# A change to a kernel

A Trainium2 kernel in raw Bass. Each change is traced through the code before it is run; then its result is given, and at the end why.

## The inputs

From the reference program:

~~~python
kernel_name = 'mk_decoder_preln_d1_seqx_r8_83f4bb'
~~~

The reference program's inputs, by name, type and shape:

~~~text
x: float32 [64, 64, 128]
ctx_768: float32 [64, 64, 96]
L0_attn_key: float32 [4, 256, 128]
L0_attn_value: float32 [4, 256, 128]
L0_attn_in_proj_weight: float32 [384, 128]
L0_attn_out_proj_weight: float32 [128, 128]
L0_xattn_Wq: float32 [128, 128]
L0_xattn_bq: float32 [128]
L0_xattn_Wk: float32 [96, 128]
L0_xattn_bk: float32 [128]
L0_xattn_Wv: float32 [96, 128]
L0_xattn_bv: float32 [128]
L0_xattn_W1: float32 [128, 256]
L0_xattn_b1: float32 [256]
L0_xattn_W2: float32 [256, 128]
L0_xattn_b2: float32 [128]
L0_ffn_wq: float32 [128, 128]
L0_ffn_wk: float32 [128, 128]
L0_ffn_wv: float32 [128, 128]
L0_ffn_wo: float32 [128, 128]
L0_ffn_w_router: float32 [128, 8]
L0_ffn_wg: float32 [8, 128, 384]
L0_ffn_wu: float32 [8, 128, 384]
L0_ffn_wd: float32 [8, 384, 128]
L0_ffn_g1: float32 [128]
L0_ffn_g2: float32 [128]
~~~

## The kernel

This version passes the check below. Parts that the changes do not touch are left out, as marked.

~~~python
from contextlib import ExitStack
import numpy as np
import concourse.bass as bass
from concourse import mybir
F32 = mybir.dt.float32
BF16 = mybir.dt.bfloat16
I32 = mybir.dt.int32
ALU = mybir.AluOpType
ACT = mybir.ActivationFunctionType
AX = mybir.AxisListType
P = 128
BATCH, SEQ, E, CE = 64, 64, 128, 96
HEADS, D = 16, 8
TOKENS = BATCH * SEQ
TILE, SUB = 512, 4
TILES = TOKENS // TILE
SUBS = TOKENS // P
EXPERTS, HIDDEN = 8, 384
HC = HIDDEN // P
FF = 256
W_GATE, W_UP, W_DOWN = 0, HIDDEN, 2 * HIDDEN
W_ALL = W_DOWN + HC * E
USED = (2 * TOKENS + EXPERTS * (P - 1)) // P
BLOCKS = USED + 1
UNROLL = 8
DUMMIES = USED - 2 * TOKENS // P
REGION = 2 * TOKENS // P
REGION_BITS = 6
assert REGION == 1 << REGION_BITS and REGION > TOKENS // P
TILES_A = 5
FULL = (2 * TILES_A * TILE - EXPERTS * (P - 1) + P - 1) // P
COVERED = (2 * TILES_A * TILE + EXPERTS * (P - 1)) // P
SEGMENTS = 2 * EXPERTS
ROW = E + 2
HELD = 4
SCALE = float(D) ** -0.5
VW = HEADS * (D + 1)
HALF = HEADS // 2
SLOTS = 4
GROUPS = HEADS // SLOTS
ROWS = P // GROUPS
QUARTER = P // 4
BANKS = 4
C_ID, C_ROT, C_LOW, C_COS, C_SIN, C_MASK, C_IOTA, C_BLK = 0, 128, 256, 384, 448, 512, 576, 584
C_ROW = C_BLK + BLOCKS
C_PAD = C_ROW + 2 * SUBS
C_NEXT = C_PAD + EXPERTS + DUMMIES
C_ALL = C_NEXT + SEGMENTS
N_FIRST_LOADS, N_LOADS = 3, 18
MOVED = 2 * SUB * 16
SCALED_FROM = 10
def slot_row(c):
    h, d = divmod(c, D)
    return h // SLOTS * ROWS + d * SLOTS + h % SLOTS
def by_slot(w):
    return w.rearrange("p (g k d) -> p g d k", g=GROUPS, d=D)
def in_slots(w):
    return w.rearrange("p (g d k) -> p g d k", g=GROUPS, d=D)
def constants():
    c = np.zeros((P, C_ALL), np.float32)
    c[:, C_ID:C_ID + P] = np.eye(P)
    half = D // 2
    for o in range(P):
        d = o % D
        if d < half:
            c[slot_row(o + half), C_ROT + slot_row(o)] = -1.0
        else:
            c[slot_row(o - half), C_ROT + slot_row(o)] = 1.0
    c[:, C_LOW:C_LOW + P] = np.triu(np.ones((P, P)), 1)
    inv = 1.0 / 10000.0 ** (np.arange(0, D, 2, dtype=np.float32) / D)
    freqs = np.einsum("i,j->ij", np.arange(SEQ, dtype=np.float32), inv)
    emb = np.concatenate([freqs, freqs], axis=-1)
    c[:, C_COS:C_COS + SEQ] = np.tile(np.repeat(np.cos(emb).T, SLOTS, axis=0), (GROUPS, 1))
    c[:, C_SIN:C_SIN + SEQ] = np.tile(np.repeat(np.sin(emb).T, SLOTS, axis=0), (GROUPS, 1))
    q, k = np.arange(P)[:, None] % SEQ, np.arange(SEQ)[None, :]
    c[:, C_MASK:C_MASK + SEQ] = np.where(k > q, -1e30, 0.0)
    c[:, C_IOTA:C_IOTA + EXPERTS] = np.arange(EXPERTS)
    c[:, C_BLK:C_BLK + BLOCKS] = np.arange(BLOCKS)
    p, sub = np.arange(P)[:, None], np.arange(SUBS)[None, :]
    for k in range(2):
        c[:, C_ROW + k * SUBS:C_ROW + (k + 1) * SUBS] = k * TOKENS + p * SUBS + sub
    c[:, C_NEXT:C_NEXT + SEGMENTS] = REGION
    c[:, C_NEXT + EXPERTS - 1] = REGION - EXPERTS * REGION
    c[:, C_PAD:C_PAD + EXPERTS + DUMMIES] = 2 * TOKENS + P * np.arange(EXPERTS + DUMMIES)[None, :] + p
    return c
SELF, CROSS, ROTARY = range(3)
KINDS = 3
JOBS = sorted(((t, k) for t in range(TILES) for k in range(KINDS)), key=lambda x: 3 * x[0] + 10 * x[1])
N_JOBS = len(JOBS)
TILE_OF, KIND_OF = [t for t, _ in JOBS], [k for _, k in JOBS]
JOB_OF = {x: n for n, x in enumerate(JOBS)}
DISTANCE = 4
assert all(JOB_OF[t, k + 1] - JOB_OF[t, k] >= DISTANCE for t in range(TILES) for k in range(KINDS - 1))
STEPS = {
    2: {SELF: (((), ("st",)), ((), ("ap",)), ((), ("xT",)), (("k",), ())),
        CROSS: (((), ("st",)), ((), ("ap", "cT")), ((), ("k",)), ((), ("xT",))),
        ROTARY: (((), ("st",)), ((), ("ap",)), ((), ("xT",)), (("k",), ("kr", "ap3")))},
    1: {SELF: ((("q",), ("v",)), ((), ()), ((), ()), ((), ())),
        CROSS: ((("q",), ("v",)), ((), ()), ((), ()), ((), ())),
        ROTARY: ((("q",), ("qr",)), ((), ("v",)), ((), ()), ((), ()))},
    -1: {SELF: (((), ()), (("oT",), ("wo",)), ((), ()), ((), ())),
         CROSS: (((), ()), (("oT",), ("h0",)), (("h1",), ()), (("ff",), ())),
         ROTARY: (((), ()), (("oT",), ("wo", "st2")), ((), ("ap2",)), ((), ("hT",)))},
    -2: {SELF: (((), ()), ((), ()), ((), ()), ((), ())),
         CROSS: (((), ()), ((), ()), ((), ()), ((), ())),
         ROTARY: (((), ("lg",)), (("c0",), ("c1", "c2")), ((), ("rk",)), (("pl",), ("s0",)))},
    -3: {SELF: (((), ()), ((), ()), ((), ()), ((), ())),
         CROSS: (((), ()), ((), ()), ((), ()), ((), ())),
         ROTARY: ((("s1",), ("s2",)), (("s3",), ()), ((), ()), ((), ()))},
}
MOVES = ("s0", "s1", "s2", "s3")
CHOICE = ("c0", "c1", "c2")
TABLES_A, TABLES_B = ("ta0", "ta1", "ta2"), ("tb0", "tb1", "tb2", "tb3", "tb4")
NOT_ON_PE = ("st", "ap", "ap3", "st2", "ap2", "pl") + CHOICE + MOVES + TABLES_A + TABLES_B
def steps_at(n, p, place):
    for away in (-3, -2, -1, 1, 2):
        if 0 <= n + away < N_JOBS and not (away == -2 and n == N_JOBS - 1 and p > 0):
            for name in STEPS[away][KIND_OF[n + away]][p][place]:
                yield name, n + away
    if n == N_JOBS - 1 and place == 1 and p < len(TABLES_A):
        yield TABLES_A[p], n
def first_steps():
    for name in ("st", "ap", "xT", "k", "q", "v"):
        yield name, 0
    for name in ("st", "ap", "xT", "k"):
        yield name, 1
LAST = N_JOBS - 1
TAIL = (
    (("oT", LAST),),
    (("c0", LAST - 2), ("wo", LAST)),
    (("c1", LAST - 2), ("st2", LAST)),
    (("c2", LAST - 2),),
    (("rk", LAST - 2),),
    (("pl", LAST - 2), ("lg", LAST - 1)),
    (("s0", LAST - 2), ("c0", LAST - 1)),
    (("s1", LAST - 2), ("c1", LAST - 1)),
    (("s2", LAST - 2), ("c2", LAST - 1)),
    (("s3", LAST - 2), ("rk", LAST - 1)),
    (("ap2", LAST), ("pl", LAST - 1)),
    (("s0", LAST - 1), ("hT", LAST)),
    (("s1", LAST - 1), ("lg", LAST)),
    (("s2", LAST - 1), ("c0", LAST)),
    (("s3", LAST - 1), ("c1", LAST)),
    (("c2", LAST),),
    (("rk", LAST),),
    (("pl", LAST),),
    (("s0", LAST), ("tb0", LAST)),
    (("s1", LAST), ("tb1", LAST)),
    (("s2", LAST), ("tb2", LAST)),
    (("s3", LAST), ("tb3", LAST)),
    (("tb4", LAST),),
)
def tail_steps(j):
    return TAIL[j + 1] if j + 1 < len(TAIL) else ()
def walk(steps, scores, shift, attend, exps):
    for n in range(N_JOBS):
        for p in range(SUB):
            following = (n, p + 1) if p < SUB - 1 else (n + 1, 0)
            if following[0] < N_JOBS:
                scores(*following)
                shift(*following)
            steps(steps_at(n, p, 0))
            if p > 0:
                attend(n, p - 1)
            elif n > 0:
                attend(n - 1, SUB - 1)
            exps(n, p)
            steps(steps_at(n, p, 1))
    attend(N_JOBS - 1, SUB - 1)
X_BANK, TAIL_BANK, Y_BANKS = 0, 1, (2, 3)
class Use:
    def __init__(self, c, bank, turn):
        self.c, self.bank, self.turn = c, bank, turn
    def filled(self):
        return self.c + 1
    def drained(self):
        return self.turn + 1
def count_uses():
    uses, norms = {}, {}
    turns = [0] * BANKS
    def new(key, bank=None):
        bank = len(uses) % BANKS if bank is None else bank
        uses[key] = Use(len(uses), bank, turns[bank])
        turns[bank] += 1
    def steps(items, bank=None):
        for name, n in items:
            if name in ("st", "st2"):
                norms[name, n] = len(norms) + 1
            if name not in NOT_ON_PE:
                new((name, n), bank)
    def exps(n, p):
        for g in range(2):
            new(("tr", n, p, g))
    steps(first_steps())
    walk(steps, lambda n, p: None, lambda n, p: None, lambda n, p: new(("att", n, p)), exps)
    held = list(turns)
    for j in range(-1, len(TAIL) - 1):
        steps(tail_steps(j), TAIL_BANK)
    return uses, norms, held
USES, NORMS, TURNS = count_uses()
THIRDS = {m: 0 for m in range(-1, len(NORMS) + 1)}
for (name, n), m in NORMS.items():
    if name == "st" and KIND_OF[n] == ROTARY:
        THIRDS[m] = TILE_OF[n] + 1
def wait(eng, sem, value):
    if value > 0:
        eng.wait_ge(sem, value)
def build(nc, a, out):
    with ExitStack() as ctx:
        _build(nc, ctx, a, out)
def _build(nc, ctx, a, out):
    def sb(name, shape, dt=F32):
        return ctx.enter_context(nc.sbuf_tensor(name, shape, dt))
    def sem(name):
        return ctx.enter_context(nc.semaphore(name))
    const = sb("const", [P, C_ALL])
    ident = const[:, C_ID:C_ID + P]
    identb = sb("identb", [P, P], BF16)
    maskb = sb("maskb", [P, SEQ], BF16)
    w_given = sb("w_given", [P, 4, P])
    w_given_f = sb("w_given_f", [P, 2, P])
    w_turned = sb("w_turned", [P, 2, P])
    w_a = sb("w_a", [P, 4, P])
    w_x = sb("w_x", [P, 3, P])
    w1 = sb("w1", [P, FF])
    w2 = sb("w2", [P, 2, P])
    w_f = sb("w_f", [P, 6, P])
    w_r = sb("w_r", [P, EXPERTS])
    cols = sb("cols", [P, 8])
    bias_qk = sb("bias_qk", [P, 2])
    w_xqk = sb("w_xqk", [P, 2, P])
    ident_slots = sb("ident_slots", [P, P])
    b2 = sb("b2", [P, E])
    w_exp = sb("w_exp", [P, EXPERTS, W_ALL])
    small = sb("small", [P, 16])
    fres = [sb(f"fres{r}", [P, SUB, E]) for r in range(4)]
    cin = [sb(f"cin{r}", [P, SUB, CE]) for r in range(2)]
    xh = sb("xh", [P, SUB, E])
    moved = [sb(f"moved{r}", [P, 2, SUB, ROW]) for r in range(2)]
    hn = [moved[r][:, 0, :, 0:E] for r in range(2)]
    hres = sb("hres", [P, SUB, E])
    stats = sb("stats", [P, SUB, 6])
    mv = [sb(f"mv{r}", [P, SUB, 2]) for r in range(2)]
    rstd = [sb(f"rstd{r}", [P, SUB]) for r in range(2)]
    rboth = [sb(f"rboth{r}", [P, SUB]) for r in range(2)]
    shift = [sb(f"shift{r}", [P, 2, SUB]) for r in range(2)]
    pt = sb("pt", [P, 4, SUB])
    xT = sb("xT", [P, TILE])
    cT = sb("cT", [CE, TILE])
    oT = sb("oT", [P, TILE])
    h1T = sb("h1T", [P, 2, TILE])
    hT = sb("hT", [P, TILE])
    qT = [sb(f"qT{r}", [P, TILE]) for r in range(2)]
    kS = [sb(f"kS{r}", [P, TILE]) for r in range(2)]
    room = [sb(f"room{r}", [P, HEADS * TILE]) for r in range(2)]
    xs = [room[0][:, HALF * TILE + t * TILE:HALF * TILE + (t + 1) * TILE].rearrange("p (s e) -> p s e", s=SUB)
          for t in range(TILES)]
    rope = room[1][:, HALF * TILE:(HALF + 4) * TILE].rearrange("p (k t) -> p k t", k=4)
    kbd = [room[r][:, 0:SLOTS * TILE].rearrange("p (h t) -> p h t", h=SLOTS) for r in range(2)]
    vbd = [sb(f"vbd{r}", [P, 2 * SUB * VW]) for r in range(2)]
    shifted = [sb(f"shifted{r}", [P, HEADS, SEQ]) for r in range(2)]
    probsT = [sb(f"probsT{r}", [P, HEADS // 2, P]) for r in range(2)]
    rmax = [sb(f"rmax{r}", [P, HEADS]) for r in range(2)]
    rden = [sb(f"rden{r}", [P, HEADS]) for r in range(2)]
    att = [sb(f"att{r}", [P, SUB, E]) for r in range(2)]
    ones = sb("ones", [P, P])
    warm = sb("warm", [P, 1])
    logits = sb("logits", [P, SUB, EXPERTS])
    top = sb("top", [P, SUB, EXPERTS])
    other = sb("other", [P, 2, SUB, EXPERTS])
    keyed = sb("keyed", [P, 2, SUB, EXPERTS])
    first_at = sb("first_at", [P, 2, SUB])
    chosen = sb("chosen", [P, 2, SUB, EXPERTS])
    sel = sb("sel", [P, SUB, EXPERTS])
    carried = sb("carried", [P, SUB + 1, EXPERTS])
    at_expert = sb("at_expert", [P, 2, SUB, EXPERTS])
    pos_f = sb("pos_f", [P, 2, SUB])
    pos_i = [sb(f"pos_i{r}", [P, 2, SUB], I32) for r in range(2)]
    gap, w1st, wsum = [sb(name, [P, SUB]) for name in ("gap", "w1st", "wsum")]
    region_at = sb("region_at", [P, EXPERTS])
    rank = sb("rank", [P, SUB + 1, EXPERTS])
    pad_at = sb("pad_at", [1, EXPERTS], I32)
    counts_i = sb("counts_i", [1, EXPERTS], I32)
    blocks_i = sb("blocks_i", [1, EXPERTS], I32)
    floors = sb("floors", [1, EXPERTS])
    marks = sb("marks", [1, 3, EXPERTS])
    marks_all = marks[:].rearrange("o k e -> o (k e)")
    done_a, covered, total = [marks[:, k, :] for k in range(3)]
    ended = sb("ended", [1, EXPERTS])
    jump = sb("jump", [1, SEGMENTS])
    ends = [sb(f"ends{k}", [1, SEGMENTS]) for k in range(2)]
    expert_at = sb("expert_at", [1, BLOCKS], I32)
# ... lines 293 to 298 left out
    def spare_pair(at, n):
        return [spare[:, at + r * n:at + (r + 1) * n] for r in range(2)]
    xb_at = SLOTS * TILE
    held_at = [xb_at + UNROLL * ROW, 6 * SLOTS * TILE // 2, 6 * SLOTS * TILE // 2 + W_DOWN, UNROLL * P]
# ... lines 303 to 312 left out
    moved_dram = nc.dram_tensor("moved_dram", [(EXPERTS * REGION + DUMMIES) * P, ROW], F32).ap()
    y_dram = nc.dram_tensor("y_dram", [2 * TOKENS + (EXPERTS + DUMMIES) * P, E], F32).ap()
    banks = ctx.enter_context(nc.psum_tensor("ps_s", [P, GROUPS, 512], F32))
    ps_s = banks[:, :, 0:SLOTS * SEQ].rearrange("p g (k s) -> p g k s", k=SLOTS)
    ring = [ctx.enter_context(nc.psum_tensor(f"ring{r}", [P, 512], F32)) for r in range(BANKS)]
# ... lines 318 to 366 left out
    PARTS = 8
# ... lines 368 to 371 left out
    def used(*key):
        return USES[key]
    chain = [0]
    def in_turn(dve, ins):
        chain[0] += 1
        ins.then_inc(dve_chain, 1)
        dve.wait_ge(dve_chain, chain[0])
    numbers = const[:, C_IOTA:C_IOTA + EXPERTS].unsqueeze(1).broadcast_to([P, SUB, EXPERTS])
    def per_expert(x):
        return x.unsqueeze(2).broadcast_to([P, SUB, EXPERTS])
    def choose_dve(dve, n):
        V, t, u = nc.vector, TILE_OF[n], used("lg", n)
        dve.wait_ge(ring_drained[u.bank], u.drained())
        for s in range(SUB):
# ... lines 386 to 395 left out
    def hot_dve(dve, n):
        V = nc.vector
        in_turn(dve, V.tensor_reduce(first_at[:, 0], keyed[:, 0], AX.X, ALU.min))
        in_turn(dve, V.tensor_tensor(chosen[:, 0], numbers, per_expert(first_at[:, 0]), ALU.is_equal))
        in_turn(dve, V.scalar_tensor_tensor(keyed[:, 1], chosen[:, 0], float(EXPERTS), keyed[:, 1], ALU.mult, ALU.add))
        in_turn(dve, V.tensor_reduce(first_at[:, 1], keyed[:, 1], AX.X, ALU.min))
        in_turn(dve, V.tensor_tensor(chosen[:, 1], numbers, per_expert(first_at[:, 1]), ALU.is_equal))
    def carry_dve(dve, n):
        V, t = nc.vector, TILE_OF[n]
        V.tensor_copy(carried[:, 0, :], region_at[:] if t == 0 else carried[:, SUB, :])
        in_turn(dve, V.tensor_tensor(sel[:], chosen[:, 0], chosen[:, 1], ALU.add))
        for s in range(SUB):
            add = V.tensor_tensor(carried[:, s + 1, :], carried[:, s, :], sel[:, s, :], ALU.add)
            if s < SUB - 1:
                in_turn(dve, add)
            else:
                add.then_inc(sel_ready, 1)
    def place_dve(dve, n):
        V, t, u = nc.vector, TILE_OF[n], used("rk", n)
        dve.wait_ge(ring_drained[u.bank], u.drained())
        in_turn(dve, V.tensor_tensor(at_expert[:], chosen[:], rank[:, 0:SUB, :].unsqueeze(1)
# ... lines 417 to 427 left out
    def row_blocks(dve, out, add):
        V = nc.vector
        in_turn(dve, V.tensor_scalar(counts_i[:], rank[0:1, SUB, :], float(add), None, ALU.add))
        in_turn(dve, V.tensor_scalar(blocks_i[:], counts_i[:], 7, None, ALU.logical_shift_right))
        in_turn(dve, V.tensor_copy(out, blocks_i[:]))
        first = const[0:1, C_IOTA:C_IOTA + EXPERTS]
        in_turn(dve, V.scalar_tensor_tensor(out, first, -float(REGION), out, ALU.mult, ALU.add))
    def sums(dve, src, n):
        V, k, b = nc.vector, 1, 0
        while k < n:
            V.tensor_copy(ends[b][:, 0:k], src[:, 0:k])
            in_turn(dve, V.tensor_tensor(ends[b][:, k:n], src[:, k:n], src[:, 0:n - k], ALU.add))
            src, b, k = ends[b], 1 - b, 2 * k
        return src[:, 0:n]
    def passed(dve, at, jumps, j):
        V, n = nc.vector, jumps.shape[1]
        block = const[0:1, C_BLK:C_BLK + j]
        sides = [past[:, k, 0:j * n].rearrange("o (j n) -> o j n", n=n) for k in range(2)]
        def wide(x):
            return x.unsqueeze(1).broadcast_to([1, j, n])
        in_turn(dve, V.tensor_tensor(sides[0], block.unsqueeze(2).broadcast_to([1, j, n]), wide(at), ALU.is_ge))
        in_turn(dve, V.tensor_tensor(sides[1], sides[0], wide(jumps), ALU.mult))
        in_turn(dve, V.reduce_sum(past_sum[:, 0, 0:j], sides[1], AX.X))
        in_turn(dve, V.tensor_tensor(past_sum[:, 1, 0:j], past_sum[:, 0, 0:j], block, ALU.add))
    def table_out(dve, lo, hi):
        V, n = nc.vector, hi - lo
        V.tensor_scalar(base_at[:, lo:hi], past_sum[:, 1, 0:n], float(P), None, ALU.mult)
        in_turn(dve, V.tensor_copy(expert_i[:, 0, 0:n], past_sum[:, 1, 0:n]))
        in_turn(dve, V.tensor_scalar(expert_i[:, 1, 0:n], expert_i[:, 0, 0:n], REGION_BITS, None,
                                     ALU.logical_shift_right))
        V.tensor_scalar(expert_at[:, lo:hi], expert_i[:, 1, 0:n], float(EXPERTS - 1), float(W_ALL),
                        ALU.min, ALU.mult).then_inc(experts_known, 1)
    def table_a_dve(dve, name):
        V = nc.vector
        if name == "ta0":
            row_blocks(dve, floors[:], 0)
            V.tensor_scalar(jump[:, 0:EXPERTS], floors[:], -1.0, float(REGION), ALU.mult, ALU.add)
            sums(dve, floors, EXPERTS)
        elif name == "ta1":
            passed(dve, ends[0][:, 0:EXPERTS], jump[:, 0:EXPERTS], FULL)
            table_out(dve, 0, FULL)
        else:
            in_turn(dve, V.tensor_scalar(ended[:], ends[0][:, 0:EXPERTS], float(FULL), None, ALU.min))
            V.tensor_copy(done_a[:, 0:1], ended[:, 0:1])
            V.tensor_tensor(done_a[:, 1:], ended[:, 1:], ended[:, 0:EXPERTS - 1], ALU.subtract)
            row_blocks(dve, covered, P - 1)
    def table_b_dve(dve, name):
        V, n = nc.vector, USED - FULL
        if name == "tb0":
            V.tensor_copy(pad_at[:], rank[0:1, SUB, :]).then_inc(pads_known, 1)
            row_blocks(dve, total, P - 1)
        elif name == "tb1":
            last = marks_all[:, 3 * EXPERTS - 1:3 * EXPERTS]
            in_turn(dve, V.tensor_tensor(jump[:], marks_all[:, 1:1 + SEGMENTS], marks_all[:, EXPERTS:], ALU.subtract))
            in_turn(dve, V.tensor_scalar(jump[:, SEGMENTS - 1:], last, -1.0, None, ALU.mult))
            in_turn(dve, V.tensor_tensor(jump[:], jump[:], const[0:1, C_NEXT:C_NEXT + SEGMENTS], ALU.add))
            in_turn(dve, V.tensor_tensor(past[:, 0, 0:SEGMENTS], marks_all[:, EXPERTS:], marks_all[:, 0:SEGMENTS],
                                         ALU.subtract))
        elif name == "tb2":
            sums(dve, past[:, 0, 0:SEGMENTS], SEGMENTS)
        elif name == "tb3":
            passed(dve, ends[1][:], jump[:], n)
        else:
            in_turn(dve, V.tensor_tensor(past_sum[:, 1, 0:n], past_sum[:, 1, 0:n],
                                         done_a[:, 0:1].broadcast_to([1, n]), ALU.add))
            table_out(dve, FULL, USED)
    def blocks(step):
        for j in range(USED):
            step(*divmod(j, UNROLL))
    def later(eng, sem_, value):
        if value > 0:
            eng.wait_ge(sem_, value)
    def there(i, c):
        return 0 <= i * UNROLL + c < USED
    g_bank = [banks[:, r, 0:HIDDEN] for r in range(2)]
    u_bank = [banks[:, 2 + r, 0:HIDDEN] for r in range(2)]
    x_bank = ring[X_BANK][:, 0:P]
    y_bank = [ring[b][:, 0:E] for b in Y_BANKS]
    first_load = COVERED + UNROLL - 2
    LOAD_AT = {first_load + 3 * t: t for t in range(TILES_A)}
    ADD_AT = {first_load + 3 * t + 2 + k: (t, k) for t in range(TILES_A) for k in range(2)}
    STORE_AT = {first_load + 3 * t + 5: t for t in range(TILES_A)}
    def y_at(t):
        if t < TILES_A:
            return y_pair[t % 2]
        sl = slice(t * SUB, (t + 1) * SUB)
        return [y_both[k][:, sl, :] for k in range(2)]
    def add_y(dve, t, k):
        V, y, sl = nc.vector, y_at(t), slice(t * SUB, (t + 1) * SUB)
        if k == 0:
            dve.wait_ge(base_ready, t + 1)
            dve.wait_ge(y_loaded[t], 32)
            V.tensor_tensor(y[0], y[0], residual[:, sl, :], ALU.add).then_inc(first_added, 1)
        else:
            dve.wait_ge(first_added, t + 1)
            V.tensor_tensor(residual[:, sl, :], y[0], y[1], ALU.add).then_inc(summed, 1)
    def load_y(eng, t):
        if 2 <= t < TILES_A:
            eng.wait_ge(summed, t - 1)
        for k in range(2):
            y_k = y_dram[k * TOKENS:(k + 1) * TOKENS].rearrange("(p s) e -> p s e", p=P)
            eng.dma_start(y_at(t)[k], y_k[:, t * SUB:(t + 1) * SUB, :]).then_inc(y_loaded[t], 16)
    def store_out(eng, t):
        eng.wait_ge(summed, t + 1)
        eng.dma_start(out_t[t], residual[:, t * SUB:(t + 1) * SUB, :]).then_inc(stored, 16)
    def experts_sp(sp):
        def store_pads():
            sp.wait_ge(pads_known, 1)
            for e in range(EXPERTS):
                at = sp.value_load(pad_at[0:1, e:e + 1], min_val=0, max_val=(EXPERTS * REGION - 1) * P)
                sp.dma_start(moved_dram[bass.ds(at, P), :], pads[:, e, :]).then_inc(pads_stored, 16)
        sp.wait_ge(experts_known, 1)
        for r in range(2):
            sp.wait_ge(rows_moved[r], MOVED * ((TILES_A + 1 - r) // 2))
        for j in range(USED):
            r = j % UNROLL
            if j == FULL - UNROLL:
                store_pads()
            if j == FULL:
                sp.wait_ge(experts_known, 2)
                for k in range(2):
                    sp.wait_ge(rows_moved[k], MOVED * TILES // 2)
                sp.wait_ge(pads_stored, 16 * (EXPERTS + DUMMIES))
            if j >= UNROLL:
                sp.wait_ge(y_stored[r], 16 * (j // UNROLL))
            at = sp.value_load(base_at[0:1, j:j + 1], min_val=0, max_val=(EXPERTS * REGION + DUMMIES - 1) * P)
            sp.dma_start(xb[r], moved_dram[bass.ds(at, P), :]).then_inc(xb_loaded[r], 16)
        for r in range(UNROLL):
            sp.wait_ge(y_stored[r], 16 * ((USED - r + UNROLL - 1) // UNROLL))
        for t in range(TILES_A, TILES):
            load_y(sp, t)
        for t in range(TILES):
            if t not in [STORE_AT[j] for j in STORE_AT if j < USED]:
                store_out(sp, t)
        sp.wait_ge(stored, 16 * TILES)
    def experts_pool(pool, steps):
        G = nc.gpsimd
        steps(tail_steps(-1))
        for j in range(USED):
            r = j % UNROLL
            pool.wait_ge(y_copied, j + 1)
            G.indirect_dma_start(out=y_dram, in_=yb[r], in_offset=None,
                                 out_offset=bass.IndirectOffsetOnAxis(ap=xb[r].bitcast(I32)[:, E:E + 1], axis=0))\
             .then_inc(y_stored[r], 16)
            steps(tail_steps(j))
    def experts_pe(pe, steps):
        mm = nc.tensor.matmul
        pe.wait_ge(experts_known, 1)
        pe.wait_ge(experts_loaded, 16 * (2 + HC))
        def expert(i, c):
            j = i * UNROLL + c
            at = expert_at[0:1, j:j + 1]
            if j == FULL:
                pe.wait_ge(experts_known, 2)
            return pe.value_load(at, min_val=0, max_val=(EXPERTS - 1) * W_ALL)
        def weights(at, column, n):
            span = (EXPERTS - 1) * W_ALL + n
            return w_exp[:].rearrange("p x c -> p (x c)")[:, column:column + span][:, bass.ds(at, n)]
        def rows_T(i, c):
            r = c % UNROLL
            pe.wait_ge(xb_loaded[r], (i + c // UNROLL) * 16 + 16)
            later(pe, xbT_copied, i * UNROLL + c)
            nc.tensor.transpose(x_bank, xb[r][:, 0:E], ident).then_inc(xbT_filled, 1)
        def gate_up(i, c):
            j, r = i * UNROLL + c, c % 2
            pe.wait_ge(xbT_copied, j + 1)
            pe.wait_ge(w_copied, j + 1)
            later(pe, h_ready, j - 1)
            for bank, column in ((g_bank, W_GATE), (u_bank, W_UP)):
                for k in range(HC):
                    w = w_held[c % HELD][:, column + k * P:column + (k + 1) * P]
                    last = mm(bank[r][:, k * P:(k + 1) * P], w, xbT[r], start=True, stop=True)
            last.then_inc(gu_filled, 1)
        def down(i, c, e):
            j, r = i * UNROLL + c, c % 2
            pe.wait_ge(h_ready, j + 1)
            later(pe, y_copied, j - 1)
            for k in range(HC):
                last = mm(y_bank[r], hh[r][:, k * P:(k + 1) * P], weights(e, W_DOWN + k * E, E),
                          start=(k == 0), stop=(k == HC - 1))
            last.then_inc(y_filled, 1)
        rows_T(0, 0)
        rows_T(0, 1)
        gate_up(0, 0)
        rows_T(0, 2)
        gate_up(0, 1)
        steps(tail_steps(-1))
        def step(i, c):
            e = expert(i, c)
            if there(i, c + 3):
                rows_T(i, c + 3)
            if there(i, c + 2):
                gate_up(i, c + 2)
            down(i, c, e)
            steps(tail_steps(i * UNROLL + c))
        blocks(step)
    def experts_act(act, steps):
        def hold_weights(i, c):
            j = i * UNROLL + c
            at = expert_at[0:1, j:j + 1]
            if j == FULL:
                act.wait_ge(experts_known, 2)
            e = act.value_load(at, min_val=0, max_val=(EXPERTS - 1) * W_ALL)
            span = (EXPERTS - 1) * W_ALL + W_DOWN
            w = w_exp[:].rearrange("p x c -> p (x c)")[:, 0:span][:, bass.ds(e, W_DOWN)]
            later(act, gu_filled, j - HELD + 1)
            nc.scalar.activation(w_held[c % HELD], w, ACT.Copy).then_inc(w_copied, 1)
        def rows_out(i, c):
            j = i * UNROLL + c
            act.wait_ge(xbT_filled, j + 1)
            later(act, gu_filled, j - 1)
            nc.scalar.activation(xbT[c % 2], x_bank, ACT.Copy).then_inc(xbT_copied, 1)
        def tanh(i, c):
            j, r = i * UNROLL + c, c % 2
            act.wait_ge(gu_filled, j + 1)
            later(act, h_ready, j - 1)
            nc.scalar.activation(th[r], g_bank[r], ACT.Tanh, scale=0.5).then_inc(tanh_ready, 1)
# ... lines 645 to 669 left out
    def experts_dve(dve, steps):
        V = nc.vector
        def gate(i, c):
            j, r = i * UNROLL + c, c % 2
            dve.wait_ge(tanh_ready, j + 1)
            V.scalar_tensor_tensor(th[r], th[r], 1.0, g_bank[r], ALU.add, ALU.mult).then_inc(gated, 1)
            later(dve, y_filled, j - 1)
            dve.wait_ge(gated, j + 1)
            V.tensor_tensor(hh[r], th[r], u_bank[r], ALU.mult).then_inc(h_ready, 1)
        def copy_y(i, c):
            r = c % UNROLL
            dve.wait_ge(y_filled, i * UNROLL + c + 1)
            later(dve, y_stored[r], (i + c // UNROLL) * 16)
            V.tensor_scalar(yb[r], y_bank[c % 2], xb[r][:, E + 1:E + 2], None, ALU.mult).then_inc(y_copied, 1)
# ... lines 684 to 686 left out
        def step(i, c):
            if there(i, c + 2):
                gate(i, c + 2)
            copy_y(i, c)
            if i * UNROLL + c in ADD_AT:
                add_y(dve, *ADD_AT[i * UNROLL + c])
            steps(tail_steps(i * UNROLL + c))
        blocks(step)
    def combine_dve(dve):
        for t in range(TILES_A, TILES):
            for k in range(2):
                add_y(dve, t, k)
# ... lines 699 to 702 left out
    def column(name, lo=0):
        return a[name][lo:lo + P].rearrange("(p o) -> p o", o=1)
    def nothing(n, p):
        pass
    @block.sync
    def _(sp):
        def load_x(t):
            sp.dma_start(xs[t], x_t[t]).then_inc(x_loaded[t], 16)
        def load_ctx(t):
            if t >= 2:
                sp.wait_ge(ring_filled, used("cT", JOB_OF[t - 2, CROSS]).filled())
            sp.dma_start(cin[t % 2][:], c_t[t]).then_inc(ctx_loaded[t % 2], 16)
        first = [(w_given[:, 0:3, :], a["L0_attn_in_proj_weight"].rearrange("(k p) e -> p k e", p=P)),
                 (const[:], a["const"]), (w_given[:, 3, :], a["L0_attn_out_proj_weight"])]
        assert len(first) == N_FIRST_LOADS
        load_x(0)
        for dst, src in first:
# ... lines 720 to 727 left out
        loads += [(cols[:, 0:1], column("L0_xattn_bq")), (cols[:, 1:2], column("L0_xattn_bk")),
# ... lines 729 to 731 left out
                  (w_r[:], a["L0_ffn_w_router"])]
        assert len(loads) == N_LOADS
        for dst, src in loads:
            sp.dma_start(dst, src).then_inc(weights_loaded, 16)
        def spread_keys(n):
            r = n % 2
            if n < 2:
                sp.wait_ge(keys_cleared[r], 2 - r)
            else:
                sp.wait_ge(scores_ready, SUB * (n - 1))
            if KIND_OF[n] == ROTARY:
                sp.wait_ge(k_rotated, TILE_OF[n] + 1)
            else:
                u = used("k", n)
                sp.wait_ge(ring_drained[u.bank], u.drained())
            for k in range(SLOTS):
                sp.dma_start(kbd[r][k:P:SLOTS, k, :], kS[r][k:P:SLOTS, :]).then_inc(kbd_loaded[r], 16)
        def store_dummies():
            sp.wait_ge(pads_ready, 1)
            for k in range(DUMMIES):
                rows = (EXPERTS * REGION + k) * P
                sp.dma_start(moved_dram[rows:rows + P, :], pads[:, EXPERTS + k, :]).then_inc(pads_stored, 16)
        def load_experts():
            sp.dma_start(w_exp[:, :, W_GATE:W_UP], a["L0_ffn_wg"].rearrange("x p h -> p x h"))\
              .then_inc(experts_loaded, 16)
            sp.dma_start(w_exp[:, :, W_UP:W_DOWN], a["L0_ffn_wu"].rearrange("x p h -> p x h"))\
              .then_inc(experts_loaded, 16)
            for k in range(HC):
                sp.dma_start(w_exp[:, :, W_DOWN + k * E:W_DOWN + (k + 1) * E],
                             a["L0_ffn_wd"][:, k * P:(k + 1) * P, :].rearrange("x p e -> p x e"))\
                  .then_inc(experts_loaded, 16)
# ... lines 763 to 780 left out
    def _(pe):
        mm = nc.tensor.matmul
        setup = banks[:, 2, :].rearrange("p (k c) -> p k c", c=P)
        def setup_first():
            pe.wait_ge(first_loaded, 16 * N_FIRST_LOADS)
            for k in range(4):
                last = nc.tensor.transpose(setup[:, k, :], w_given[:, k, :], ident)
            last.then_inc(setup_filled, 1)
            pe.wait_ge(setup_drained, 1)
# ... lines 790 to 802 left out
        def transposes(ps_g, src, rows=P):
            for s in range(SUB):
                last = nc.tensor.transpose(ps_g[0:rows, s * P:(s + 1) * P], src[:, s, :], ident)
            return last
        def values(ps_g, src, w):
            halves = w.rearrange("p (k q d) -> p q k d", q=2, d=D)
            for b in range(2 * SUB):
                for q in range(2):
                    o = ps_g[SEQ * q:SEQ * q + SEQ, b * SEQ:(b + 1) * SEQ].rearrange("p (k d) -> p k d", d=D)
                    last = mm(o, src[:, b * SEQ:(b + 1) * SEQ], halves[:, q], start=True, stop=True)
            return last
        def drained(u):
            pe.wait_ge(ring_drained[u.bank], u.drained())
        def free(u):
            wait(pe, ring_drained[u.bank], u.drained() - 1)
        def use(name, n):
            if name in NOT_ON_PE:
                return
            kind, r, t = KIND_OF[n], n % 2, TILE_OF[n]
            u = used(name, n)
            ps_g = ring[u.bank]
            if name == "xT":
                pe.wait_ge(normed, NORMS["st", n])
            elif name == "hT":
                pe.wait_ge(normed, NORMS["st2", n])
            elif name == "cT":
                pe.wait_ge(ctx_loaded[t % 2], 16 * (t // 2 + 1))
            elif name == "oT":
                drained(used("att", n, SUB - 1))
            elif name in ("wo", "h0", "h1"):
                drained(used("oT", n))
            elif name == "ff":
                drained(used("h0", n))
                drained(used("h1", n))
            elif name == "lg":
                drained(used("hT", n))
            elif name == "rk":
                pe.wait_ge(sel_ready, t + 1)
                pe.wait_ge(pool_const, 2)
            else:
                drained(used("cT" if kind == CROSS and name != "q" else "xT", n))
            free(u)
            if name == "xT":
                last = transposes(ps_g, xh)
            elif name == "cT":
                last = transposes(ps_g, cin[t % 2], CE)
            elif name == "oT":
                last = transposes(ps_g, att[r])
            elif name == "hT":
                last = transposes(ps_g, hn[t % 2])
            elif name == "wo":
                w = w_a[:, 3, :] if kind == SELF else w_f[:, 5, :]
                for s in range(SUB):
                    last = mm(ps_g[:, s * P:(s + 1) * P], oT[:, s * P:(s + 1) * P], w, start=True, stop=True)
            elif name in ("h0", "h1"):
                k = int(name[1])
                last = mm(ps_g[:], w1[:, k * P:(k + 1) * P], oT[:], start=True, stop=True)
            elif name == "ff":
                for s in range(SUB):
                    for k in range(2):
                        last = mm(ps_g[:, s * P:(s + 1) * P], h1T[:, k, s * P:(s + 1) * P], w2[:, k, :],
                                  start=(k == 0), stop=(k == 1))
            elif name == "lg":
                for s in range(SUB):
                    last = mm(ps_g[:, s * EXPERTS:(s + 1) * EXPERTS], hT[:, s * P:(s + 1) * P], w_r[:],
                              start=True, stop=True)
            elif name == "rk":
                rank = ps_g[:, 0:SUB * EXPERTS].rearrange("p (s e) -> p s e", s=SUB)
                mm(rank, const[:, C_LOW:C_LOW + P], sel[:], start=True, stop=False)
# ... lines 872 to 875 left out
            elif name == "v":
                src, w = {SELF: (xT, w_a[:, 2, :]), CROSS: (cT, w_x[0:CE, 2, :]), ROTARY: (xT, w_f[:, 2, :])}[kind]
                last = values(ps_g, src, w)
            else:
                w = {(SELF, "q"): w_a[:, 0, :], (SELF, "k"): w_a[:, 1, :], (CROSS, "q"): w_xqk[:, 0, :],
                     (CROSS, "k"): w_xqk[0:CE, 1, :], (ROTARY, "q"): w_f[:, 0, :], (ROTARY, "k"): w_f[:, 1, :],
                     (ROTARY, "qr"): w_f[:, 3, :], (ROTARY, "kr"): w_f[:, 4, :]}[kind, name]
                last = mm(ps_g[:], w, (cT if kind == CROSS and name == "k" else xT)[:], start=True, stop=True)
            last.then_inc(ring_filled, 1)
        def scores(n, p):
# ... lines 886 to 895 left out
            if p == 0:
                pe.wait_ge(kbd_loaded[r], 16 * SLOTS * (n // 2 + 1))
                if KIND_OF[n] == ROTARY:
                    pe.wait_ge(q_rotated, TILE_OF[n] + 1)
                else:
                    drained(used("q", n))
            for b in range(2):
# ... lines 903 to 908 left out
        def transpose_scores(n, p):
            pe.wait_ge(centered, n * SUB + p + 1)
            flat = shifted[p % 2][:].rearrange("p h k -> p (h k)")
            for g in range(2):
                u = used("tr", n, p, g)
                free(u)
                for k in range(4):
                    c = (4 * g + k) * P
                    last = nc.tensor.transpose(ring[u.bank][:, k * P:(k + 1) * P], flat[:, c:c + P], ident)
                last.then_inc(ring_filled, 1)
# ... lines 919 to 933 left out
        def steps(items):
            for name, n in items:
                use(name, n)
# ... lines 937 to 946 left out
    def _(act):
# ... lines 948 to 962 left out
        def apply(n):
            m, t, kind = NORMS["st", n], TILE_OF[n], KIND_OF[n]
            act.wait_ge(factors_ready, m)
            r = m % 2
            for s in range(SUB):
                bias = shift[r][:, 1 if kind == ROTARY else 0, s:s + 1]
                scale = (rboth if kind == ROTARY else rstd)[r][:, s:s + 1]
                last = nc.scalar.activation(xh[:, s, :], xs[t][:, s, :], ACT.Identity, bias=bias, scale=scale)
            last.then_inc(normed, 1)
        def apply_third(n):
            m, t = NORMS["st", n], TILE_OF[n]
            r = m % 2
            for s in range(SUB):
                last = nc.scalar.activation(fres[t % 4][:, s, :], xs[t][:, s, :], ACT.Identity,
                                            bias=shift[r][:, 0, s:s + 1], scale=rstd[r][:, s:s + 1])
            last.then_inc(third_rows, 1)
        def apply_rms(n):
            m, t = NORMS["st2", n], TILE_OF[n]
            act.wait_ge(factors_ready, m)
            wait(act, rows_moved[t % 2], MOVED * (t // 2))
            for s in range(SUB):
                last = nc.scalar.activation(hn[t % 2][:, s, :], hres[:, s, :], ACT.Copy, scale=rstd[m % 2][:, s:s + 1])
            last.then_inc(normed, 1)
        def values_out(u, n):
            act.wait_ge(ring_filled, u.filled())
            v = vbd[n % 2][:].rearrange("p (k c) -> p k c", c=2 * (D + 1))
            ps = ring[u.bank][:].rearrange("p (k c) -> p k c", c=D)
            for q in range(2):
                rows = slice(SEQ * q, SEQ * q + SEQ)
                last = nc.scalar.activation(v[rows, :, q * (D + 1):q * (D + 1) + D], ps[rows], ACT.Copy)
            last.then_inc(ring_drained[u.bank], 1)
        def use(name, n):
            kind, r = KIND_OF[n], n % 2
            if name == "ap":
                apply(n)
            elif name == "ap2":
                apply_rms(n)
            elif name == "ap3":
                apply_third(n)
            elif name in ("lg", "rk"):
                u, t = used(name, n), TILE_OF[n]
                ps = ring[u.bank][:].rearrange("p (s e) -> p s e", e=EXPERTS)
                if name == "lg":
                    wait(act, sel_ready, t)
                    act.wait_ge(ring_filled, u.filled())
                    nc.scalar.activation(logits[:], ps[:, 0:SUB, :], ACT.Copy).then_inc(ring_drained[u.bank], 1)
                else:
                    wait(act, rows_known, t)
                    act.wait_ge(ring_filled, u.filled())
                    rows = SUB + 1 if t in (TILES_A - 1, TILES - 1) else SUB
                    nc.scalar.activation(rank[:, 0:rows, :], ps[:, 0:rows, :], ACT.Copy)\
                      .then_inc(ring_drained[u.bank], 1)
                    act.wait_ge(gap_ready, t + 1)
                    nc.scalar.activation(w1st[:], gap[:], ACT.Exp).then_inc(weight_ready, 1)
            if name in MOVES + CHOICE + TABLES_A + TABLES_B or name in ("pl", "st", "ap", "ap3", "st2", "ap2", "wo", "ff", "lg", "rk", "qr", "kr") or (kind == ROTARY and name in ("q", "k")):
                return
            u = used(name, n)
            if name == "v":
                values_out(u, n)
                return
            if name == "k":
                wait(act, kbd_loaded[r], 16 * SLOTS * (n // 2))
# ... lines 1025 to 1028 left out
            elif name == "cT":
                ins = nc.scalar.activation(cT[:], ps_g[0:CE, :], ACT.Copy)
            elif name == "oT" and kind == CROSS:
                ins = nc.scalar.activation(oT[:], ps_g[:], ACT.Identity, bias=cols[:, 2:3])
            elif name == "oT":
                ins = nc.scalar.activation(oT[:], ps_g[:], ACT.Copy)
            elif name == "hT":
                ins = nc.scalar.activation(hT[:], ps_g[:], ACT.Copy)
            elif name in ("h0", "h1"):
                k = int(name[1])
                ins = nc.scalar.activation(h1T[:, k, :], ps_g[:], ACT.Relu, bias=cols[:, 3 + k:4 + k])
            elif name == "q":
                ins = (nc.scalar.activation(qT[r][:], ps_g[:], ACT.Identity, bias=bias_qk[:, 0:1]) if kind == CROSS
                       else nc.scalar.activation(qT[r][:], ps_g[:], ACT.Copy))
            elif name == "k":
                ins = (nc.scalar.activation(kS[r][:], ps_g[:], ACT.Identity, bias=bias_qk[:, 1:2]) if kind == CROSS
                       else nc.scalar.activation(kS[r][:], ps_g[:], ACT.Copy))
            ins.then_inc(ring_drained[u.bank], 1)
        def steps(items):
            for name, n in items:
                use(name, n)
# ... lines 1050 to 1074 left out
    def _(dve):
        V = nc.vector
        def shift_scores(n, p):
            pair = n * SUB + p
            dve.wait_ge(scores_ready, pair + 1)
            V.reduce_max(rmax[p % 2][:].rearrange("p (g k) -> p g k", g=GROUPS), ps_s, AX.X).then_inc(rmax_ready, 1)
            if pair >= 2:
                dve.wait_ge(ring_filled, used("tr", *divmod(pair - 2, SUB), 1).filled())
            dve.wait_ge(rmax_ready, pair + 1)
            V.tensor_tensor(shifted[p % 2][:].rearrange("p (g k) s -> p g k s", g=GROUPS), ps_s,
                            rmax[p % 2][:].rearrange("p (g k) -> p g k", g=GROUPS).unsqueeze(3)
                            .broadcast_to([P, GROUPS, SLOTS, SEQ]), ALU.subtract)\
             .then_inc(centered, 1)
        def normalise(n, p):
            r, u = n % 2, used("att", n, p)
            dve.wait_ge(ring_filled, u.filled())
            o = ring[u.bank][:, 0:VW].rearrange("p (h c) -> p h c", h=HEADS)
            V.reciprocal(rden[p % 2][:], o[:, :, D]).then_inc(rden_ready, 1)
            dve.wait_ge(rden_ready, n * SUB + p + 1)
            V.tensor_tensor(att[r][:, p, :].rearrange("p (h d) -> p h d", h=HEADS), o[:, :, 0:D],
                            rden[p % 2][:].unsqueeze(2).broadcast_to([P, HEADS, D]), ALU.mult)\
             .then_inc(ring_drained[u.bank], 1)
        def stats_of(m, src):
            wait(dve, mv_ready, m - 1)
            for s in range(SUB):
                last = V.bn_stats(stats[:, s, :], src[:, s, :])
            last.then_inc(stats_ready, 1)
            wait(dve, factors_ready, m - 2)
            dve.wait_ge(stats_ready, m)
            for s in range(SUB):
                last = V.bn_aggr(mv[m % 2][:, s, :], stats[:, s, :])
            last.then_inc(mv_ready, 1)
        def table(c):
            return const[:, c:c + SEQ].unsqueeze(1).broadcast_to([P, 2 * SUB, SEQ])
        def by_seq(ap):
            return ap.rearrange("p (b q) -> p b q", q=SEQ)
        def use(name, n):
            kind, t = KIND_OF[n], TILE_OF[n]
            if name == "st":
                if kind == SELF:
                    dve.wait_ge(x_loaded[t], 16)
                else:
                    u = used("wo" if kind == CROSS else "ff", JOB_OF[t, kind - 1])
                    dve.wait_ge(ring_drained[u.bank], u.drained())
                stats_of(NORMS["st", n], xs[t])
            elif name == "st2":
                u = used("wo", n)
                dve.wait_ge(ring_drained[u.bank], u.drained())
                stats_of(NORMS["st2", n], hres)
            elif name == "c0":
                choose_dve(dve, n)
            elif name == "c1":
                hot_dve(dve, n)
            elif name == "c2":
                carry_dve(dve, n)
            elif name == "pl":
                place_dve(dve, n)
            elif name in TABLES_A:
                table_a_dve(dve, name)
            elif name in TABLES_B:
                table_b_dve(dve, name)
            elif name in ("wo", "ff", "qr", "kr") or (kind == ROTARY and name in ("q", "k")):
                u = used(name, n)
                if name == "ff":
                    dve.wait_ge(b2_added, t + 1)
                elif name == "wo" and kind == ROTARY:
                    wait(dve, base_ready, t)
                    dve.wait_ge(third_rows, t + 1)
# ... lines 1143 to 1149 left out
                by_sub = ps_g[:].rearrange("p (s e) -> p s e", s=SUB)
                if name == "ff" or name == "wo" and kind == SELF:
                    V.tensor_tensor(xs[t], by_sub, xs[t], ALU.add).then_inc(drained, 1)
                elif name == "wo":
                    V.tensor_tensor(hres[:], by_sub, fres[t % 4][:], ALU.add).then_inc(drained, 1)
                else:
                    k = ("q", "qr", "k", "kr").index(name)
                    V.tensor_tensor(by_seq(rope[:, k, :]), by_seq(ps_g[:]), table(C_SIN if k % 2 else C_COS), ALU.mult)\
                     .then_inc(drained, 1)
        def steps(items):
            for name, n in items:
                use(name, n)
# ... lines 1162 to 1188 left out
    def _(pool):
        G = nc.gpsimd
# ... lines 1191 to 1197 left out
        def step(out_, x, y, op, last=None):
            wait(pool, pool_step, count[0])
            ins = G.tensor_tensor(out_, x, y, op)
            ins.then_inc(pool_step, 1)
            count[0] = count[0] + 1
            if last is not None:
                pool.wait_ge(pool_step, count[0])
                pool.sem_inc(last, 1)
        def layer_norm(m, both):
# ... lines 1207 to 1214 left out
            if both:
# ... lines 1216 to 1220 left out
                step(shift[r][:, 1, :], zero, pt[:, 3, :], ALU.subtract, factors_ready)
            else:
                step(shift[r][:, 0, :], zero, pt[:, 3, :], ALU.subtract, factors_ready)
        def rms(m):
            r = m % 2
            var, mean = mv[r][:, :, 1], mv[r][:, :, 0]
            pool.wait_ge(mv_ready, m)
            wait(pool, normed, m - 2)
            wait(pool, third_rows, THIRDS[m - 2])
            step(pt[:, 0, :], mean, mean, ALU.mult)
            step(pt[:, 1, :], pt[:, 0, :], var, ALU.add)
            step(pt[:, 2, :], pt[:, 1, :], eps6, ALU.add)
            step(rstd[r][:], pt[:, 2, :], neg_half, ALU.pow, factors_ready)
        def use(name, n):
            kind, t, r = KIND_OF[n], TILE_OF[n], n % 2
            if name == "st":
                layer_norm(NORMS["st", n], kind == ROTARY)
            elif name == "st2":
                rms(NORMS["st2", n])
            elif name == "ap" and kind == CROSS:
                pool.wait_ge(normed, NORMS["st", n])
                G.tensor_tensor(xs[t], xs[t], b2[:].unsqueeze(1).broadcast_to([P, SUB, E]),
                                ALU.add).then_inc(b2_added, 1)
            elif name == "ap2":
                G.tensor_tensor(xs[t], hres[:], xs[t], ALU.add).then_inc(base_ready, 1)
                pool.wait_ge(normed, NORMS["st2", n])
                wait(pool, rows_moved[t % 2], MOVED * (t // 2))
                G.tensor_copy(moved[t % 2][:, 1, :, 0:E], hn[t % 2]).then_inc(doubled, 1)
# ... lines 1249 to 1256 left out
            elif name in ("qr", "kr"):
                u = used(name, n)
                pool.wait_ge(ring_drained[u.bank], u.drained())
                if name == "kr":
                    wait(pool, kbd_loaded[r], 16 * SLOTS * (n // 2))
                    G.tensor_tensor(kS[r][:], rope[:, 2, :], rope[:, 3, :], ALU.add).then_inc(k_rotated, 1)
                else:
                    G.tensor_tensor(qT[r][:], rope[:, 0, :], rope[:, 1, :], ALU.add).then_inc(q_rotated, 1)
        def steps(items):
            for name, n in items:
                use(name, n)
# ... lines 1268 to 1290 left out
INPUTS = ["x", "ctx_768", "L0_attn_in_proj_weight", "L0_attn_out_proj_weight",
# ... lines 1292 to 1295 left out
def kernel(**inputs):
# ... lines 1297 to 1303 left out
    args = {n[3:]: nc.dram_tensor(n, v.shape, _mybir.dt.from_np(v.dtype), kind="ExternalInput").ap()
            for n, v in arrays.items()}
    out = nc.dram_tensor("out", (BATCH, SEQ, E), F32, kind="ExternalOutput").ap()
    build(nc, args, out)
    r = _run(nc, [arrays], core_ids=[0])
    return r.results[0]["out"]
~~~

## The check

Each version is built for the chip and then run in the instruction-level simulator with its race detector on. The run must end, and the outputs must be finite and agree with the reference within bounds. A version can fail by a data race, a semaphore race, a deadlock, NaN or inf, wrong values, a read of memory that it has not written, or a refusal by the build. The simulator fills memory that was never written with NaN and refuses most reads of bytes that still belong to an earlier tile.

## Change 1, to the kernel above

~~~diff
--- before.py
+++ after.py
@@ -125,33 +125,36 @@
     for name in ("st", "ap", "xT", "k"):
         yield name, 1
 LAST = N_JOBS - 1
-TAIL = (
-    (("oT", LAST),),
-    (("c0", LAST - 2), ("wo", LAST)),
-    (("c1", LAST - 2), ("st2", LAST)),
-    (("c2", LAST - 2),),
-    (("rk", LAST - 2),),
-    (("pl", LAST - 2), ("lg", LAST - 1)),
-    (("s0", LAST - 2), ("c0", LAST - 1)),
-    (("s1", LAST - 2), ("c1", LAST - 1)),
-    (("s2", LAST - 2), ("c2", LAST - 1)),
-    (("s3", LAST - 2), ("rk", LAST - 1)),
-    (("ap2", LAST), ("pl", LAST - 1)),
-    (("s0", LAST - 1), ("hT", LAST)),
-    (("s1", LAST - 1), ("lg", LAST)),
-    (("s2", LAST - 1), ("c0", LAST)),
-    (("s3", LAST - 1), ("c1", LAST)),
-    (("c2", LAST),),
-    (("rk", LAST),),
-    (("pl", LAST),),
-    (("s0", LAST), ("tb0", LAST)),
-    (("s1", LAST), ("tb1", LAST)),
-    (("s2", LAST), ("tb2", LAST)),
-    (("s3", LAST), ("tb3", LAST)),
-    (("tb4", LAST),),
-)
+TAIL_AT = {
+    -1: (("oT", LAST),),
+    0: (("c0", LAST - 2),),
+    1: (("wo", LAST), ("c1", LAST - 2)),
+    2: (("c2", LAST - 2),),
+    3: (("st2", LAST),),
+    4: (("rk", LAST - 2),),
+    5: (("lg", LAST - 1),),
+    6: (("pl", LAST - 2), ("s0", LAST - 2)),
+    7: (("s1", LAST - 2), ("c0", LAST - 1)),
+    8: (("s2", LAST - 2), ("c1", LAST - 1)),
+    9: (("s3", LAST - 2), ("c2", LAST - 1)),
+    11: (("rk", LAST - 1),),
+    12: (("ap2", LAST),),
+    13: (("pl", LAST - 1), ("s0", LAST - 1)),
+    14: (("s1", LAST - 1), ("hT", LAST)),
+    15: (("s2", LAST - 1), ("lg", LAST)),
+    16: (("s3", LAST - 1), ("c0", LAST)),
+    17: (("c1", LAST),),
+    18: (("c2", LAST),),
+    20: (("rk", LAST),),
+    22: (("pl", LAST), ("s0", LAST)),
+    23: (("s1", LAST), ("tb0", LAST)),
+    24: (("s2", LAST), ("tb1", LAST), ("tb2", LAST)),
+    25: (("s3", LAST), ("tb3", LAST)),
+    26: (("tb4", LAST),),
+}
+assert max(TAIL_AT) < FULL - 4
 def tail_steps(j):
-    return TAIL[j + 1] if j + 1 < len(TAIL) else ()
+    return TAIL_AT.get(j, ())
 def walk(steps, scores, shift, attend, exps):
     for n in range(N_JOBS):
         for p in range(SUB):
@@ -194,7 +197,7 @@
     steps(first_steps())
     walk(steps, lambda n, p: None, lambda n, p: None, lambda n, p: new(("att", n, p)), exps)
     held = list(turns)
-    for j in range(-1, len(TAIL) - 1):
+    for j in range(-1, FULL):
         steps(tail_steps(j), TAIL_BANK)
     return uses, norms, held
 USES, NORMS, TURNS = count_uses()
@@ -541,9 +544,8 @@
             sp.wait_ge(rows_moved[r], MOVED * ((TILES_A + 1 - r) // 2))
         for j in range(USED):
             r = j % UNROLL
-            if j == FULL - UNROLL:
+            if j == FULL:
                 store_pads()
-            if j == FULL:
                 sp.wait_ge(experts_known, 2)
                 for k in range(2):
                     sp.wait_ge(rows_moved[k], MOVED * TILES // 2)
~~~

### Trace

1. The diff, hunk by hunk.
   - `TAIL` becomes the dictionary `TAIL_AT`, keyed by block number -1 to 26, with `assert max(TAIL_AT) < FULL - 4`. It moves the tail steps of the last three ROTARY jobs and the table steps, touching ring bank 1, `logits`, `rank`, `sel`, `chosen`, `moved`, `pos_i`, `hres` and `marks`.
   - `count_uses` walks `range(-1, FULL)` instead of the tuple's length.
   - `experts_sp` runs `store_pads()` at `j == FULL`, formerly at `FULL - UNROLL`; this touches `pads_known`, `pads_stored` and `moved_dram`.

2. Constants. USED = 9208 // 128 = 71 and DUMMIES = 7. FULL = 4231 // 128 = 33 and COVERED = 6136 // 128 = 47. The assertion reads 26 < 29, and `FULL` is defined above it. The last three jobs have keys 35, 38 and 41, so LAST-2, LAST-1 and LAST are the ROTARY jobs of tiles 5, 6 and 7.

3. Is any step lost or doubled? Tile 5 has c0@0, c1@1, c2@2, rk@4, pl@6 and s0..s3@6..9; its `lg` comes from `steps_at` at n = LAST, p = 0. Tile 6 has lg@5, c0@7, c1@8, c2@9, rk@11, pl@13 and s0..s3@13..16. Tile 7 has oT@-1, wo@1, st2@3, ap2@12, hT@14, lg@15, c0@16, c1@17, c2@18, rk@20, pl@22 and s0..s3@22..25. The tables are tb0@23, tb1 and tb2@24, tb3@25, tb4@26. Each old entry appears once. Keys 10, 19 and 21 are absent, and `.get(j, ())` gives an empty tuple there.

4. Ring bookkeeping. The PE uses in the tail are oT, wo, rk(5), lg(6), rk(6), hT, lg(7), rk(7), the same order as before. All take `TAIL_BANK` = 1, while experts use ring banks 0, 2 and 3. `range(-1, 33)` covers key 26, so no `USES` key is missing. Each use runs `free(u)`, which waits for the previous drain: rk(5)@4 waits on wo drained by DVE@1, lg(6)@5 waits on rk(5) drained by ACT@4, and rk(6)@11 waits on lg(6) drained by ACT@5. PSUM bank 1 therefore stays ordered.

5. Does lg(6)@5, now ahead of pl(5)@6, overwrite something pl still needs? ACT has `wait(act, sel_ready, t)` with t = 6, so c2(5) has finished, and c0(5) with it. The shown start of `place_dve` uses `chosen` and `rank`; its remaining lines are left out. That ACT wait never ordered against pl, and the old lg(6) on ACT could also run before DVE's pl(5). The printed protocol protects `logits` through c2 only, so the moved position opens no ordering that was closed.

6. Single buffers on DVE. `chosen` is written by c1(6)@8, after pl(5)@6 reads it, and by c1(7)@17, after pl(6)@13. `sel` and `carried` are rewritten by c2(6)@9. PE's rk(5) reads `sel`; c0(6)@7 waits for lg(6) drained, lg(6) follows rk(5) on PE, and the Trainium skill states that matmuls start and complete in program order. For tile 7 the same chain runs rk(6)@11, lg(7)@15, c0(7)@16, c2(7)@18.

7. `rank`. ACT's rk waits `rows_known` >= t: 6 for tile 6, given by pl(5)@6, and 7 for tile 7, given by pl(6)@13. Both precede rk@11 and rk@20. Row SUB is written only for t = 4 and t = 7, so tb0@23, after pl(7)@22 has waited on that drain, reads tile 7's totals.

8. Could pl and s0 in the same step hang Pool? Pool at j = 6 waits y_copied 7, issues its scatter, then takes s0(5). DVE at j = 6 has already run `copy_y` and goes to pl, which waits on ACT's rk(5)@4. No wait there points back to Pool's step 6. The move lines on Pool are left out.

9. Pool stalls against the SP loads. PE step j runs `rows_T(j+3)`, whose load waits for the scatter of block j-5, so Pool must have finished tail j-6. Pool's tail k may then need PE work only up to about k+5. s0(6)@13 needs rk(6)@11, and s0(7)@22 needs rk(7)@20. All fit.

10. ap2@12. ACT and Pool wait rows_moved[1] >= MOVED * 3, which needs tiles 1, 3 and 5; tile 5's s3 is issued at 9. ACT also needs `factors_ready` from Pool's `rms`@3, which needs DVE's st2@3, after wo@1. hT@14 follows through `normed`. On Pool the base addition and the doubled copy still precede tile 7's s0@22.

11. The merged tb1 and tb2. tb1's last operation writes `past[:, 0, 0:SEGMENTS]` through `in_turn`, which waits on its own count. `sums` then starts with a copy of `past`, so the read follows a completed write. Sixteen segments give passes k = 1, 2, 4, 8, ending in `ends[1]`, which tb3 reads at 25.

12. `store_pads` at j = 33. Were it left at j = 25, PE step 23 would need block 26's load behind a wait for tb0@23; is that why it moved? At 33, loads 0 to 32 are already queued, so PE can pass step 29 without it. The SP waits need tb0@23, tb4@26 and Pool's s3(7)@25, all reachable before PE's `rows_T(33)` in step 30. `experts_known` >= 2 comes after tb4@26, which needs gate(28), hence gate_up(28) in PE step 26.

13. ACT's `hold_weights(33)` also waits `experts_known` 2; its placement in the step is left out. Its own guard is gu_filled >= 30, that is gate_up(29) in PE step 27, and a lead of about three blocks puts it at ACT step 30, past tanh(28). The assertion 26 < 29 leaves more than that lead.

14. Are pads late for a reader? Blocks below 33 are full ones from the first five tiles. At j = 33 SP waits pads_stored >= 16 * 15 after the eight pad stores and seven dummy stores. The pad rows start at `pad_at`, beyond each expert's rows, so they touch neither the scatters nor the earlier reads.

15. Do longer-lived tail buffers meet expert buffers? oT is read at PE step 1 rather than 0, and hres until 12 rather than 9. The lines that lay out `spare` are left out. All eight xb slots are in use by block 7, already before the old final hres read, and `oT`, `hres` and `att` are printed as their own allocations. The y loads with t < 5 begin at block 53.

16. Weighing. No certain fault appears, and the producers lie earlier than, or in the same step as, their consumers. The riskiest new access is SP's load of block 33 after the late pads, closed by `sp.wait_ge(pads_stored, 16 * (EXPERTS + DUMMIES))`; next is `hold_weights(33)`, a possible hang if ACT ran further ahead than its guard allows. The forecast is a pass.

Verdict before the run: it passes the check (chance of passing: 87 in 100).

### Result

The version passed the check. It also gave the right result on a Trainium2 chip.

## Why change 1 passed

A near version deadlocked:

~~~text
DeadlockException: Deadlock detected!
simulate(): machine quiescent with 6 timeline(s) still parked — deadlock:
  Core 0: DVE waits for ACT, ACT waits for PE, PE waits for SP, SP waits for DVE.
  Core 0: DVE is stuck at I-16423 (TensorScalarPtr, kernel.py:678): tanh_ready (Sem176) is 24 and must be >= 25. ACT I-13398 (Activation, kernel.py:647) would add 1, but comes 8 instructions after I-13379, where ACT is stuck; 46 more instructions would add to it.
[cut]
~~~

From that version to this one:

~~~diff
--- before.py
+++ after.py
@@ -545,7 +545,6 @@
         for j in range(USED):
             r = j % UNROLL
-            if j == FULL - UNROLL:
+            if j == FULL:
                 store_pads()
-            if j == FULL:
                 sp.wait_ge(experts_known, 2)
                 for k in range(2):
~~~

The easiest place to break was SP's block loop. SP is one queue, and `store_pads()` starts with `sp.wait_ge(pads_known, 1)`, so every later row load stays behind it. `pads_known` now comes from `tb0` in DVE's step 23.

With `if j == FULL:` (33), loads 0 to 32 are already issued. PE first needs load 33 in step 30, through `rows_T(i, c + 3)`. By then DVE can have reached `tb0` at 23 and `tb4` at 26, which supply `pads_known` and the second `experts_known`.

The near version kept `j == FULL - UNROLL`, which is 25. DVE stopped with `tanh_ready` at 24 and 25 needed. That count is `gate(24)`, run in DVE's step 22, before `tb0`. `tanh(24)` needs `gate_up(24)`, which PE issues in step 22 only after `rows_T(25)`. Load 25 sits behind SP's wait for `tb0`. The message names this ring: DVE, ACT, PE, SP, DVE. The printed part does not name `pads_known`, but that is the only semaphore signalled by DVE on which SP waits at block 25 in `experts_sp`.

In the kernel before the change, `tb0` stood at block 17, so the wait at 25 was harmless. The deciding rule comes from the code: a blocked wait in SP's stream holds back the loads that its own producer needs.

The trace in hindsight. Step 12 decided it: it asked what block 25 would have meant and placed the wait against PE's lookahead. The near run confirms that danger, and the ring closes one trip sooner than the example given there, at PE step 22 and block 25's load. 

The pass settles for this build the doubt in step 13, where the place of `hold_weights(33)` in ACT's step was a guess on left-out lines. Steps 5 and 7 leaned on the unprinted part of `place_dve`, step 8 on Pool's unprinted moves, and step 15 on the unprinted layout of `spare`; the run showed no fault there.

To carry over. When a step that signals a semaphore is moved later in a pipelined loop, find the queue that waits for it and count which loads stand behind that wait. Compare the first block held back with the furthest block the producer's engines need, lookahead included, to reach the signal.
